# A change to a kernel

A Trainium2 kernel in raw Bass. Each change is traced through the code before it is run; then its result is given, and at the end why.

## The inputs

From the reference program:

~~~python
kernel_name = 'mk_adj_resnorm_d1_adj_128_1341cc'
_drawn_inputs = setup_inputs
def setup_inputs(seed: int = 0):
    np.random.seed(seed)
    _w = jnp.asarray
    def _rec_inputs():
        import jax
        import jax.numpy as jnp
        _gk = jax.random.key(seed)
        x = -0.000929 + 1 * jax.random.normal(jax.random.fold_in(_gk, 1), (8192, 128), jnp.float32)
        _a = jax.random.bernoulli(jax.random.fold_in(_gk, 2), 0.00390625, (8192, 8192))
        _a = jnp.logical_or(_a, jnp.swapaxes(_a, -1, -2))
        _a = jnp.logical_or(_a, jnp.eye(8192, dtype=bool))
        adj = _a.astype(jnp.int32)
        return x, adj
    x, adj = _rec_inputs()
    def _L0_gnn_setup():
        import jax, jax.numpy as jnp
        import numpy as np
        N = 8192
        IN = 128
        OUT = 128
        THR = 0.0001
        ALPHA = 0.2
        NEG = -1000000000.0
        key = jax.random.key(seed)
        k1, k2, k3, k4 = jax.random.split(key, 4)
        inp = jax.random.normal(k1, (N, IN), jnp.float32)
        W = jax.random.normal(k2, (IN, OUT), jnp.float32) * (1.414 * np.sqrt(2.0 / (IN + OUT)))
        a = jax.random.normal(k3, (2 * OUT, 1), jnp.float32) * (1.414 * np.sqrt(2.0 / (2 * OUT + 1)))
        adj = jax.random.randint(k4, (N, N), 0, 2, jnp.int32)
        return {'input': inp, 'W': W, 'a': a, 'adj': adj, 'M': N}
    _L0_gnn_all = _L0_gnn_setup()
    _L0_gnn_in = {k: v for k, v in _L0_gnn_all.items() if k in ('W', 'a', )}
    del _L0_gnn_all
    return {
        "x": x,
        "adj": adj,
        "L0_gnn_W": _L0_gnn_in["W"],
        "L0_gnn_a": _L0_gnn_in["a"],
    }
def setup_inputs(seed=0):
    import zlib
    import numpy as np
    out = dict(_drawn_inputs(seed))
    spreads = {}
    factors = {}
    for name, (base, spread) in spreads.items():
        noise = np.random.default_rng([zlib.crc32(name.encode()), seed]).standard_normal(out[name].shape)
        drawn = base * np.exp(spread * noise) if base else spread * noise
        out[name] = jnp.asarray(drawn.astype(out[name].dtype))
    for name, factor in factors.items():
        out[name] = (out[name] * factor).astype(out[name].dtype)
    return out
~~~

## The kernel

This version passes the check below. Lines that stand in the diff are not repeated here, as marked.

~~~python
# ... lines 1 to 7 stand in the diff
    AX = mybir.AxisListType
    N, F = x.shape
    P = 128
    NT = N // P
    CH = 2048
    NCH = N // CH
    GB = 8
    GC = GB * P
    NG = N // GC
    GPC = CH // GC
    NTR = 2
    AHEAD = 3
    NPT = 4
# ... lines 21 to 30 stand in the diff
    with ctx:
        def sb(name, shape, dt=fp32):
            return ctx.enter_context(nc.sbuf_tensor(name, shape, dt))
# ... lines 34 to 46 stand in the diff
        adj_sb = sb("adj_sb", [P, NCH, CH], i32)
# ... lines 48 to 83 stand in the diff
        consts_ready = sem("consts_ready")
        weights_loaded = sem("weights_loaded")
        WT_done = sem("WT_done")
# ... lines 87 to 112 stand in the diff
        thr_done = sem("thr_done")
        tr_done = sem("tr_done")
        evac_done = sem("evac_done")
        mm_done = sem("mm_done")
        g_ready = sem("g_ready")
        neg_ready = sem("neg_ready")
        eneg_ready = sem("eneg_ready")
        xres_loaded = [sem(f"xres_loaded{i}") for i in range(2)]
        y_link = sem("y_link")
# ... lines 122 to 130 stand in the diff
            for semaphore, value in waits:
                eng.wait_ge(semaphore, value)
            eng.sem_inc(passed, 1)
        def slots(eng, slot, last_lag, ahead=0, head=4):
            def straight(k):
                slot(k, k % 2, lambda lag: 0 <= k - lag < NT)
            for k in range(head):
                straight(k)
            with eng.Fori(head // 2, NT // 2 - ahead) as i:
                for u in range(2):
                    slot(i * 2 + u, u, lambda lag: True)
            for k in range(NT - 2 * ahead, NT + last_lag):
                straight(k)
        @block.sync
        def _(sp):
# ... lines 146 to 265 stand in the diff
                for u in range(2):
                    first(i * 2 + u, u, False)
            def relu(k, u, c):
# ... lines 269 to 277 stand in the diff
                nc.scalar.activation(pc, pc, ACT.Exp, bias=shift[:, u:u + 1],
                                     accum_out=sum_c[:, u, c:c + 1]).then_inc(exp_done, 1)
            def evac(k, g):
                n = k * NG + g
                act.wait_ge(tr_done, n + 1)
# ... lines 283 to 288 stand in the diff
                    act.wait_ge(rowmax_ready, k + 1)
                    nc.scalar.mul(shift[:, u:u + 1], row_max[:, u:u + 1], -1.0).then_inc(shift_ready, 1)
                    act.wait_ge(shift_ready, k + 1)
                    exp(k, u, 0)
                for c in range(NCH):
                    if live(0) and c + 1 < NCH:
                        exp(k, u, c + 1)
                    if live(1):
                        for g in range(c * GPC, (c + 1) * GPC):
# ... lines 298 to 351 stand in the diff
                    for c in range(NCH):
# ... lines 353 to 358 stand in the diff
                            accum_out=n_inv[:, u, c:c + 1]).then_inc(adj_used, 1)
                        wait_apart(dve, (adj_used, n + 1), (relu_done, n + 1))
                        nc.vector.tensor_tensor_reduce(
                            out=p_sb[:, u, cols], in0=p_sb[:, u, cols], in1=w_sb[:, c % 2, :],
                            scale=BIG, scalar=-4.0 * BIG, op0=ALU.subtract, op1=ALU.max,
                            accum_out=max_c[:, u, c:c + 1]).then_inc(masked_ready, 1)
# ... lines 365 to 372 stand in the diff
                        nc.vector.scalar_tensor_tensor(out=pc, in0=pc, scalar=stats[:, v, 1:2], in1=pc,
                                                       op0=ALU.is_ge, op1=ALU.mult).then_inc(thr_done, 1)
                        if c == 0:
# ... lines 376 to 434 stand in the diff
                    if g % GPC == 0:
                        pe.wait_ge(thr_done, k * NCH + (g // GPC + 1))
                    if not peeled or n >= NTR:
                        pe.wait_ge(evac_done, n + (1 - NTR))
                    for b in range(GB):
                        at = g * GC + b * P
                        last = nc.tensor.transpose(tr_ps[g % NTR][:, b * P:(b + 1) * P],
                                                   p_sb[:, u, at:at + P], ident[:, :])
                    last.then_inc(tr_done, 1)
                def products(g):
                    pe.wait_ge(evac_done, k * NG + (g + 1))
                    if g == 0 and (not peeled or k >= 2):
                        pe.wait_ge(g_ready, k - 1)
                    for b in range(GB):
                        j = g * GB + b
                        last = nc.tensor.matmul(acc_ps[u][:, 0:F], pT[:, g % NPT, b * P:(b + 1) * P],
                                                h_sb[:, j, :], start=(j == 0), stop=(j == NT - 1))
                    last.then_inc(mm_done, 1)
                for g in range(NG + AHEAD):
                    if g < NG:
                        transposes(g)
                    if g >= AHEAD:
                        products(g - AHEAD)
            for k in range(2):
                tile(k, k, True)
            with pe.Fori(1, NT // 2) as i:
                for u in range(2):
                    tile(i * 2 + u, u, False)
_INS = ["x", "adj", "L0_gnn_W", "L0_gnn_a"]
def kernel(**inputs):
    import numpy as _np
    import concourse.bacc as _bacc
    from concourse import mybir as _mybir
    from concourse.bass_utils import run_bass_kernel_spmd as _run
    nc = _bacc.Bacc("TRN2", target_bir_lowering=False, num_devices=1)
    arrays, args = {}, []
    for name in _INS:
        array = _np.ascontiguousarray(inputs[name])
        arrays[f"in_{name}"] = array
# ... lines 474 to 480 stand in the diff
~~~

## The check

Each version is built for the chip and then run in the instruction-level simulator with its race detector on. The run must end, and the outputs must be finite and agree with the reference within bounds. A version can fail by a data race, a semaphore race, a deadlock, NaN or inf, wrong values, a read of memory that it has not written, or a refusal by the build. The simulator fills memory that was never written with NaN and refuses most reads of bytes that still belong to an earlier tile. The race detector takes semaphore waits and drains, with what follows from them, as order. Queue order serves between TensorE's matmuls and transposes, except in the row-tile case below; on another engine it does not order a compute instruction's write after an earlier compute instruction's read, whatever the distance. It also counts as data races, when nothing orders them, two engines on one PSUM bank and 32-partition quadrant, reads included; two matmuls from different row tiles of one tiling mode into one bank and quadrant; and two Pool instructions in which different Q7 cores both read or both write the same 16 partitions, the cores being counted from each operand's start partition. A wait on an engine's compute instruction covers its earlier compute instructions. Most reads of SBUF or PSUM bytes last written under another tensor's name are refused, padding included.

## Change 1, to the kernel above

~~~diff
--- before.py
+++ after.py
@@ -1,7 +1,7 @@
 import concourse.bass as bass
 from concourse import mybir
 from contextlib import ExitStack
-def graph_attention_layer(nc, x, adj, W, a, out):
+def graph_attention_layer(nc, x, adj, W, a, q_dram, out):
     fp32, u8, i32 = mybir.dt.float32, mybir.dt.uint8, mybir.dt.int32
     ALU = mybir.AluOpType
     ACT = mybir.ActivationFunctionType
@@ -21,10 +21,12 @@
     XB = 4
     XC = XB * P
     NX = NT // XB
+    NXB = 4
     ALPHA, THR, EPS = 0.2, 1e-4, 1e-5
     BIG = float(2 ** 60)
     x_tiles = x.rearrange("(t p) f -> t p f", p=P)
     x_steps = x.rearrange("(s t p) f -> s p t f", t=XB, p=P)
+    q_flat = q_dram.rearrange("t p -> (t p)")
     adj_tiles = adj.rearrange("(t p) n -> t p n", p=P)
     out_tiles = out.rearrange("(t p) f -> t p f", p=P)
     ctx = ExitStack()
@@ -34,13 +36,11 @@
         def sem(name):
             return ctx.enter_context(nc.semaphore(name))
         ident = sb("ident", [P, P])
-        ones = sb("ones", [P, P])
+        ones = sb("ones", [1, P])
         W_sb = sb("W_sb", [P, F])
         WT_sb = sb("WT_sb", [P, P])
         a3 = sb("a3", [P, 3])
         Wa = sb("Wa", [P, 3])
-        Wdst = sb("Wdst", [P, P])
-        Wsum = sb("Wsum", [P, P])
         h_sb = sb("h_sb", [P, NT, F])
         s_col = sb("s_col", [P, NT, 3])
         q_row = sb("q_row", [P, N])
@@ -48,36 +48,38 @@
         w_sb = sb("w_sb", [P, 2, CH])
         p_sb = sb("p_sb", [P, 2, N])
         pT = sb("pT", [P, NPT, GC])
-        x_in = pT[:, 0, :].rearrange("p (s t f) -> p s t f", s=2, t=XB)
-        xT = pT[:, 1, :].rearrange("p (s c) -> p s c", s=2)
+        xT = pT[:, 0, :].rearrange("p (s c) -> p s c", s=2)
+        x_in = p_sb[:, 1, 0:NXB * XC].rearrange("p (s t f) -> p s t f", s=NXB, t=XB)
         n_inv = sb("n_inv", [P, 2, NCH])
-        q_min = sb("q_min", [P, NX])
+        d_max = sb("d_max", [P, 2])
         K_sb = sb("K_sb", [P, 2])
+        q_col = sb("q_col", [P, NT])
+        qT_sb = sb("qT_sb", [NT, P])
         r_bias = sb("r_bias", [P, NT])
         max_c = sb("max_c", [P, 2, NCH])
         row_max = sb("row_max", [P, 2])
         shift = sb("shift", [P, 2])
-        dead_row = p_sb[:, 1, :]
         sum_c = sb("sum_c", [P, 2, NCH])
-        stats = sb("stats", [P, 2, 4])
+        stats = sb("stats", [P, 2, 3])
+        addends = sb("addends", [P, 2, 3, NCH])
         gate = sb("gate", [P, 2, 3])
         g_sb = sb("g_sb", [P, 2, F])
         neg = sb("neg", [P, 2, F])
         e_neg = sb("e_neg", [P, 2, F])
         x_res = sb("x_res", [P, 2, F])
         y_sb = sb("y_sb", [P, 2, F])
-        elu = sb("elu", [P, F])
+        rest = sb("rest", [P, 2, F])
         moments = sb("moments", [P, 2, 6])
-        eps = sb("eps", [P, 1])
-        ln = sb("ln", [P, 2, 6])
-        rs = sb("rs", [P, 2, 3])
+        consts = sb("consts", [P, 4])
+        ln = sb("ln", [P, 2, 2])
+        rs = sb("rs", [P, 2, 7])
         o_sb = sb("o_sb", [P, 2, F])
         tr_ps = [ctx.enter_context(nc.psum_tensor(f"tr_ps{i}", [P, GC], fp32)) for i in range(NTR)]
         acc_ps = [ctx.enter_context(nc.psum_tensor(f"acc_ps{i}", [P, 512], fp32)) for i in range(2)]
-        h_ps = ctx.enter_context(nc.psum_tensor("h_ps", [P, 512], fp32))
-        s_ps = ctx.enter_context(nc.psum_tensor("s_ps", [P, 512], fp32))
-        xT_ps, d_ps = tr_ps[0][:, 0:512], tr_ps[0][:, 512:1024]
-        sum_ps = tr_ps[1][:, 0:512]
+        h_ps = [ctx.enter_context(nc.psum_tensor(f"h_ps{i}", [P, 512], fp32)) for i in range(2)]
+        xT_ps = [tr_ps[i][:, 0:512] for i in range(2)]
+        s_ps = [tr_ps[i][:, 512:512 + 3 * XB] for i in range(2)]
+        k_ps = acc_ps[1]
         w_ps = acc_ps[0]
         passed = sem("passed")
         consts_zeroed = sem("consts_zeroed")
@@ -87,26 +89,30 @@
         WT_copied = sem("WT_copied")
         Wa_done = sem("Wa_done")
         Wa_copied = sem("Wa_copied")
-        W_ready = sem("W_ready")
-        xin_loaded = [sem(f"xin_loaded{i}") for i in range(2)]
+        x_loaded = [sem(f"x_loaded{i}") for i in range(NXB)]
         xT_done = sem("xT_done")
         xT_copied = sem("xT_copied")
         first_mm = sem("first_mm")
-        rows_copied = sem("rows_copied")
         h_copied = sem("h_copied")
         adj_loaded = [sem(f"adj_loaded{c}") for c in range(NCH)]
         adj_used = sem("adj_used")
         inv_ready = sem("inv_ready")
         masked_ready = sem("masked_ready")
         rowmax_ready = sem("rowmax_ready")
-        qmin_done = sem("qmin_done")
+        dmax_done = sem("dmax_done")
+        dmaxT_done = sem("dmaxT_done")
+        dtop_done = sem("dtop_done")
+        dtop_spread = sem("dtop_spread")
         K_ready = sem("K_ready")
-        q_ready = sem("q_ready")
+        q_link = sem("q_link")
+        qT_done = sem("qT_done")
+        qT_copied = sem("qT_copied")
+        q_stored = sem("q_stored")
+        q_loaded = [sem(f"q_loaded{c}") for c in range(NCH)]
         bias_ready = sem("bias_ready")
         shift_ready = sem("shift_ready")
         relu_done = sem("relu_done")
         exp_done = sem("exp_done")
-        stats_link = sem("stats_link")
         stats_ready = sem("stats_ready")
         gate_link = sem("gate_link")
         gate_ready = sem("gate_ready")
@@ -122,9 +128,9 @@
         y_ready = sem("y_ready")
         moments_ready = sem("moments_ready")
         var_ready = sem("var_ready")
-        log_ready = sem("log_ready")
+        root_link = sem("root_link")
         rs_ready = sem("rs_ready")
-        out_link = sem("out_link")
+        out_ready = sem("out_ready")
         out_stored = [sem(f"out_stored{i}") for i in range(2)]
         block = ctx.enter_context(nc.Block())
         def wait_apart(eng, *waits):
@@ -146,120 +152,99 @@
             sp.dma_start(W_sb[:, :], W).then_inc(weights_loaded, 16)
             sp.dma_start(a3[:, 0:1], a[0:F, :]).then_inc(weights_loaded, 16)
             sp.dma_start(a3[:, 1:2], a[F:2 * F, :]).then_inc(weights_loaded, 16)
-            for s in range(2):
-                sp.dma_start(x_in[:, s, :, :], x_steps[s]).then_inc(xin_loaded[s], 16)
+            for s in range(NXB):
+                sp.dma_start(x_in[:, s, :, :], x_steps[s]).then_inc(x_loaded[s], 16)
+            with sp.Fori(1, NX // NXB) as i:
+                for b in range(NXB):
+                    sp.wait_ge(xT_done, i * NXB + (b + 1 - NXB))
+                    sp.dma_start(x_in[:, b, :, :], x_steps[bass.ds(i * NXB + b, 1)]
+                                 .rearrange("s p t f -> p (s t) f")).then_inc(x_loaded[b], 16)
             for c in range(NCH):
                 sp.dma_start(adj_sb[:, c, :], adj_tiles[0, :, c * CH:(c + 1) * CH])\
                   .then_inc(adj_loaded[c], 16)
-            with sp.Fori(1, NX // 2) as i:
-                for u in range(2):
-                    sp.wait_ge(xT_done, i * 2 + (u - 1))
-                    sp.dma_start(x_in[:, u, :, :], x_steps[bass.ds(i * 2 + u, 1)].rearrange("s p t f -> p (s t) f"))\
-                      .then_inc(xin_loaded[u], 16)
-            with sp.Fori(1, NT) as k:
+            sp.wait_ge(qT_copied, 1)
+            sp.dma_start(q_dram, qT_sb[:, :]).then_inc(q_stored, 16)
+            sp.wait_ge(q_stored, 16)
+            for c in range(NCH):
+                sp.dma_start(q_row[:, c * CH:(c + 1) * CH],
+                             q_flat[c * CH:(c + 1) * CH].partition_broadcast(P))\
+                  .then_inc(q_loaded[c], 16)
+            def slot(k, u, live):
+                v = 1 - u
                 for c in range(NCH):
-                    sp.wait_ge(adj_used, k * NCH + (c + 1 - NCH))
-                    sp.dma_start(adj_sb[:, c, :],
-                                 adj_tiles[bass.ds(k, 1), :, c * CH:(c + 1) * CH]
-                                 .rearrange("t p n -> (t p) n"))\
-                      .then_inc(adj_loaded[c], 16)
+                    if live(0) and not (isinstance(k, int) and k == 0):
+                        sp.wait_ge(adj_used, k * NCH + (c + 1 - NCH))
+                        sp.dma_start(adj_sb[:, c, :],
+                                     adj_tiles[bass.ds(k, 1), :, c * CH:(c + 1) * CH]
+                                     .rearrange("t p n -> (t p) n"))\
+                          .then_inc(adj_loaded[c], 16)
+                    if c == 0 and live(3):
+                        if not isinstance(k, int) or k >= 5:
+                            sp.wait_ge(y_ready, k - 4)
+                        sp.dma_start(x_res[:, v, :], x_tiles[bass.ds(k - 3, 1)]
+                                     .rearrange("t p f -> (t p) f")).then_inc(xres_loaded[v], 16)
+                    if c == 1 and live(6):
+                        sp.wait_ge(out_ready, k - 5)
+                        sp.dma_start(out_tiles[bass.ds(k - 6, 1)].rearrange("t p f -> (t p) f"),
+                                     o_sb[:, u, :]).then_inc(out_stored[u], 16)
+            slots(sp, slot, 6, head=6)
+            for u in range(2):
+                sp.wait_ge(out_stored[u], 16 * (NT // 2))
         @block.gpsimd
         def _(pool):
             nc.gpsimd.memset(ident[:, :], 0.0).then_inc(consts_zeroed, 1)
             nc.gpsimd.memset(ones[:, :], 1.0).then_inc(consts_ready, 1)
             nc.gpsimd.memset(a3[:, 2:3], 1.0).then_inc(consts_ready, 1)
-            nc.gpsimd.memset(eps[:, :], EPS).then_inc(consts_ready, 1)
+            for i, value in enumerate((EPS, -EPS / 2, 1.5, float(CH))):
+                nc.gpsimd.memset(consts[:, i:i + 1], value).then_inc(consts_ready, 1)
             pool.wait_ge(consts_zeroed, 1)
             nc.gpsimd.affine_select(out=ident[:, :], in_=ident[:, :], compare_op=ALU.not_equal,
                                     fill=1.0, base=0, pattern=[[-1, P]], channel_multiplier=1)\
               .then_inc(consts_ready, 1)
             def slot(k, u, live):
                 v = 1 - u
-                if live(0):
-                    pool.wait_ge(exp_done, (k + 1) * NCH)
-                    nc.gpsimd.tensor_tensor(sum_c[:, u, 0:2], sum_c[:, u, 0:2], sum_c[:, u, 2:4],
-                                            ALU.add).then_inc(stats_link, 1)
-                    nc.gpsimd.tensor_tensor(n_inv[:, u, 0:2], n_inv[:, u, 0:2], n_inv[:, u, 2:4],
-                                            ALU.add).then_inc(stats_link, 1)
-                    pool.wait_ge(stats_link, k * 4 + 2)
-                    nc.gpsimd.tensor_tensor(stats[:, u, 0:1], sum_c[:, u, 0:1], sum_c[:, u, 1:2],
-                                            ALU.add).then_inc(stats_link, 1)
-                    nc.gpsimd.tensor_tensor(stats[:, u, 2:3], n_inv[:, u, 0:1], n_inv[:, u, 1:2],
-                                            ALU.add).then_inc(stats_link, 1)
-                    wait_apart(pool, (stats_link, k * 4 + 4))
-                    nc.gpsimd.tensor_scalar(stats[:, u, 3:4], stats[:, u, 2:3], -1.0, float(N),
-                                            ALU.mult, ALU.add).then_inc(stats_ready, 1)
-                    nc.gpsimd.tensor_scalar(stats[:, u, 1:2], stats[:, u, 0:1], THR, 0.0,
-                                            ALU.mult, ALU.add).then_inc(stats_ready, 1)
                 if live(2):
-                    if not isinstance(k, int) or k >= 4:
-                        pool.wait_ge(y_ready, k - 3)
-                    pool.dma_start(x_res[:, u, :], x_tiles[bass.ds(k - 2, 1)]
-                                   .rearrange("t p f -> (t p) f")).then_inc(xres_loaded[u], 16)
                     wait_apart(pool, (g_ready, k - 1))
                     nc.gpsimd.tensor_scalar(neg[:, u, :], g_sb[:, u, :], 0.0, 0.0, ALU.min, ALU.add)\
                       .then_inc(neg_ready, 1)
                 if live(3):
                     j = k - 3
-                    nc.gpsimd.tensor_scalar(elu[:, :], g_sb[:, v, :], 0.0, -1.0, ALU.max, ALU.add)\
-                      .then_inc(y_link, 1)
-                    pool.wait_ge(y_link, j * 2 + 1)
-                    pool.wait_ge(eneg_ready, k - 2)
-                    nc.gpsimd.tensor_tensor(elu[:, :], elu[:, :], e_neg[:, v, :], ALU.add)\
-                      .then_inc(y_link, 1)
-                    pool.wait_ge(y_link, j * 2 + 2)
                     if isinstance(k, int):
                         pool.wait_ge(xres_loaded[v], 16 * (j // 2 + 1))
                     else:
                         pool.wait_ge(xres_loaded[v], (j + (1 if u == 0 else 2)) * 8)
-                    nc.gpsimd.tensor_tensor(y_sb[:, v, :], elu[:, :], x_res[:, v, :], ALU.add)\
+                    pool.wait_ge(eneg_ready, k - 2)
+                    nc.gpsimd.scalar_tensor_tensor(out=rest[:, v, :], in0=x_res[:, v, :], scalar=-1.0,
+                                                   in1=e_neg[:, v, :], op0=ALU.add, op1=ALU.add)\
+                      .then_inc(y_link, 1)
+                    pool.wait_ge(y_link, j + 1)
+                    nc.gpsimd.scalar_tensor_tensor(out=y_sb[:, v, :], in0=g_sb[:, v, :], scalar=0.0,
+                                                   in1=rest[:, v, :], op0=ALU.max, op1=ALU.add)\
                       .then_inc(y_ready, 1)
                 if live(4):
                     j = k - 4
-                    pool.wait_ge(rs_ready, k - 3)
-                    nc.gpsimd.tensor_tensor(ln[:, u, 2:3], rs[:, u, 1:2], rs[:, u, 1:2], ALU.mult)\
-                      .then_inc(out_link, 1)
-                    pool.wait_ge(out_link, j * 5 + 1)
-                    nc.gpsimd.tensor_tensor(ln[:, u, 3:4], ln[:, u, 2:3], rs[:, u, 2:3], ALU.mult)\
-                      .then_inc(out_link, 1)
-                    wait_apart(pool, (out_link, j * 5 + 2))
-                    nc.gpsimd.tensor_scalar(ln[:, u, 4:5], ln[:, u, 3:4], -0.5, 1.5,
-                                            ALU.mult, ALU.add).then_inc(out_link, 1)
-                    pool.wait_ge(out_link, j * 5 + 3)
-                    nc.gpsimd.tensor_tensor(ln[:, u, 5:6], ln[:, u, 4:5], rs[:, u, 1:2], ALU.mult)\
-                      .then_inc(out_link, 1)
                     if not isinstance(k, int):
-                        wait_apart(pool, (out_link, j * 5 + 4), (out_stored[u], (j - u) * 8))
+                        wait_apart(pool, (rs_ready, k - 3), (out_stored[u], (j - u) * 8))
                     else:
-                        pool.wait_ge(out_link, j * 5 + 4)
+                        pool.wait_ge(rs_ready, k - 3)
                         if j >= 2:
                             pool.wait_ge(out_stored[u], 16 * (j // 2))
-                    nc.gpsimd.tensor_scalar(o_sb[:, u, :], y_sb[:, u, :], ln[:, u, 0:1], ln[:, u, 5:6],
-                                            ALU.subtract, ALU.mult).then_inc(out_link, 1)
-                    pool.wait_ge(out_link, j * 5 + 5)
-                    pool.dma_start(out_tiles[bass.ds(j, 1)].rearrange("t p f -> (t p) f"),
-                                   o_sb[:, u, :]).then_inc(out_stored[u], 16)
+                    nc.gpsimd.tensor_scalar(o_sb[:, u, :], y_sb[:, u, :], ln[:, u, 0:1], rs[:, u, 6:7],
+                                            ALU.subtract, ALU.mult).then_inc(out_ready, 1)
             slots(pool, slot, 4, head=6)
-            for u in range(2):
-                pool.wait_ge(out_stored[u], 16 * (NT // 2))
         @block.scalar
         def _(act):
             nc.scalar.preload_act_table_set("natural_log_exp_and_others")
-            act.wait_ge(consts_ready, 4)
+            act.wait_ge(consts_ready, 7)
             act.wait_ge(WT_done, 1)
             nc.scalar.copy(WT_sb[:, :], w_ps[:, 0:P]).then_inc(WT_copied, 1)
             act.wait_ge(Wa_done, 1)
             nc.scalar.copy(Wa[:, :], w_ps[:, 128:131]).then_inc(Wa_copied, 1)
-            act.wait_ge(Wa_copied, 1)
-            nc.scalar.mul(Wdst[:, :], ones[:, :], Wa[:, 1:2]).then_inc(W_ready, 1)
-            nc.scalar.mul(Wsum[:, :], ones[:, :], Wa[:, 2:3]).then_inc(W_ready, 1)
             def first(s, u, peeled):
                 act.wait_ge(xT_done, s + 1)
                 if not peeled:
                     act.wait_ge(first_mm, s - 1)
-                nc.scalar.copy(xT[:, u, :], xT_ps).then_inc(xT_copied, 1)
-                act.wait_ge(first_mm, s + 1)
-                nc.scalar.mul(q_row[:, bass.ds(s * XC, XC)], d_ps, -ALPHA / BIG).then_inc(rows_copied, 1)
+                nc.scalar.copy(xT[:, u, :], xT_ps[u]).then_inc(xT_copied, 1)
             for s in range(2):
                 first(s, s, True)
             with act.Fori(1, NX // 2) as i:
@@ -269,9 +254,9 @@
                 nc.scalar.activation(p_sb[:, u, c * CH:(c + 1) * CH], q_row[:, c * CH:(c + 1) * CH],
                                      ACT.Relu, bias=r_bias[:, bass.ds(k, 1)],
                                      scale=-(1 - ALPHA) / ALPHA).then_inc(relu_done, 1)
-            act.wait_ge(q_ready, NCH)
             act.wait_ge(bias_ready, 1)
             for c in range(NCH):
+                act.wait_ge(q_loaded[c], 16)
                 relu(0, 0, c)
             def exp(k, u, c):
                 pc = p_sb[:, u, c * CH:(c + 1) * CH]
@@ -283,6 +268,11 @@
                 if not isinstance(n, int) or n >= NPT:
                     act.wait_ge(mm_done, n + (1 - NPT))
                 nc.scalar.copy(pT[:, g % NPT, :], tr_ps[g % NTR][:, :]).then_inc(evac_done, 1)
+            def root(u, to, values, function=ACT.Identity, **kw):
+                nc.scalar.activation(rs[:, u, to:to + 1], values, function, **kw).then_inc(root_link, 1)
+            def stat(u, to, values, **kw):
+                nc.scalar.activation(addends[:, u, to, :], values, ACT.Identity,
+                                     accum_out=stats[:, u, to:to + 1], **kw).then_inc(stats_ready, 1)
             def slot(k, u, live):
                 v = 1 - u
                 if live(0):
@@ -298,54 +288,70 @@
                             evac(k - 1, g)
                     if live(-1):
                         relu(k + 1, v, c)
+                    if c == 1 and live(4):
+                        act.wait_ge(var_ready, k - 3)
+                        root(u, 0, ln[:, u, 1:2], bias=consts[:, 0:1])
+                        root(u, 1, ln[:, u, 1:2], scale=-0.5, bias=consts[:, 1:2])
+                    if c == 2 and live(4):
+                        act.wait_ge(root_link, (k - 4) * 6 + 1)
+                        root(u, 2, rs[:, u, 0:1], ACT.Ln)
+                    if c == 3 and live(4):
+                        act.wait_ge(root_link, (k - 4) * 6 + 3)
+                        root(u, 3, rs[:, u, 2:3], ACT.Exp, scale=-0.5)
                 if live(3):
                     act.wait_ge(neg_ready, k - 2)
                     nc.scalar.activation(e_neg[:, v, :], neg[:, v, :], ACT.Exp).then_inc(eneg_ready, 1)
                 if live(4):
-                    act.wait_ge(var_ready, k - 3)
-                    nc.scalar.activation(rs[:, u, 2:3], ln[:, u, 1:2], ACT.Identity, bias=eps[:, :])\
-                      .then_inc(log_ready, 1)
-                    act.wait_ge(log_ready, (k - 4) * 2 + 1)
-                    nc.scalar.activation(rs[:, u, 0:1], rs[:, u, 2:3], ACT.Ln).then_inc(log_ready, 1)
-                    act.wait_ge(log_ready, (k - 3) * 2)
-                    nc.scalar.activation(rs[:, u, 1:2], rs[:, u, 0:1], ACT.Exp, scale=-0.5)\
-                      .then_inc(rs_ready, 1)
+                    act.wait_ge(root_link, (k - 4) * 6 + 4)
+                    root(u, 4, rs[:, u, 3:4], scale=rs[:, u, 3:4])
+                if live(0):
+                    act.wait_ge(exp_done, (k + 1) * NCH)
+                    stat(u, 0, sum_c[:, u, :])
+                    stat(u, 1, sum_c[:, u, :], scale=THR)
+                if live(4):
+                    act.wait_ge(root_link, (k - 4) * 6 + 5)
+                    root(u, 5, rs[:, u, 4:5], scale=rs[:, u, 1:2], bias=consts[:, 2:3])
+                if live(0):
+                    stat(u, 2, n_inv[:, u, :], scale=-1.0, bias=consts[:, 3:4])
+                if live(4):
+                    act.wait_ge(root_link, (k - 3) * 6)
+                    nc.scalar.activation(rs[:, u, 6:7], rs[:, u, 5:6], ACT.Identity,
+                                         scale=rs[:, u, 3:4]).then_inc(rs_ready, 1)
             slots(act, slot, 4, ahead=1)
         @block.vector
         def _(dve):
-            def first(s):
+            def first(s, u):
                 dve.wait_ge(first_mm, s + 1)
                 nc.vector.tensor_copy(h_sb[:, bass.ds(s * XB, XB), :],
-                                      h_ps[:, :].rearrange("p (t f) -> p t f", t=XB)).then_inc(h_copied, 1)
+                                      h_ps[u][:, :].rearrange("p (t f) -> p t f", t=XB)).then_inc(h_copied, 1)
                 nc.vector.tensor_copy(s_col[:, bass.ds(s * XB, XB), :],
-                                      s_ps[:, 0:3 * XB].rearrange("p (t f) -> p t f", t=XB))\
-                  .then_inc(h_copied, 1)
-                nc.vector.tensor_scalar(dead_row[:, bass.ds(s * XC, XC)], sum_ps, 0.0, None,
-                                        ALU.is_equal).then_inc(h_copied, 1)
-                dve.wait_ge(rows_copied, s + 1)
-                nc.vector.tensor_reduce(q_min[:, bass.ds(s, 1)], q_row[:, bass.ds(s * XC, XC)], AX.X,
-                                        ALU.min).then_inc(qmin_done, 1)
-            with dve.Fori(0, NX) as s:
-                first(s)
-            dve.wait_ge(qmin_done, NX)
-            nc.vector.tensor_reduce(K_sb[:, 1:2], q_min[:, :], AX.X, ALU.min).then_inc(K_ready, 1)
-            dve.wait_ge(K_ready, 1)
-            nc.vector.tensor_scalar(K_sb[:, 0:1], K_sb[:, 1:2], -1.0, None, ALU.mult).then_inc(K_ready, 1)
+                                      s_ps[u].rearrange("p (t f) -> p t f", t=XB)).then_inc(h_copied, 1)
+            with dve.Fori(0, NX // 2) as i:
+                for u in range(2):
+                    first(i * 2 + u, u)
+            dve.wait_ge(h_copied, NX * 2)
+            nc.vector.tensor_reduce(d_max[:, 0:1], s_col[:, :, 1:2].rearrange("p t a -> p (t a)"),
+                                    AX.X, ALU.max).then_inc(dmax_done, 1)
+            dve.wait_ge(dmaxT_done, 1)
+            nc.vector.tensor_reduce(d_max[0:1, 1:2], k_ps[0:1, 0:P], AX.X, ALU.max).then_inc(dtop_done, 1)
+            dve.wait_ge(dtop_spread, 1)
+            nc.vector.tensor_scalar(K_sb[:, 0:1], k_ps[:, P:P + 1], ALPHA / BIG, None, ALU.mult)\
+              .then_inc(K_ready, 1)
+            nc.vector.tensor_scalar(K_sb[:, 1:2], k_ps[:, P:P + 1], (1 - ALPHA) / BIG, None, ALU.mult)\
+              .then_inc(K_ready, 1)
             dve.wait_ge(K_ready, 2)
-            nc.vector.tensor_scalar(K_sb[:, 1:2], K_sb[:, 0:1], (1 - ALPHA) / ALPHA, None,
-                                    ALU.mult).then_inc(K_ready, 1)
-            dve.wait_ge(h_copied, NX * 3)
-            for c in range(NCH):
-                cols = slice(c * CH, (c + 1) * CH)
-                nc.vector.scalar_tensor_tensor(out=q_row[:, cols], in0=q_row[:, cols],
-                                               scalar=K_sb[:, 0:1], in1=dead_row[:, cols],
-                                               op0=ALU.add, op1=ALU.max).then_inc(q_ready, 1)
-            dve.wait_ge(K_ready, 3)
+            nc.vector.tensor_scalar(q_col[:, :], s_col[:, :, 1:2].rearrange("p t a -> p (t a)"),
+                                    -ALPHA / BIG, K_sb[:, 0:1], ALU.mult, ALU.add).then_inc(q_link, 1)
+            dve.wait_ge(q_link, 1)
+            nc.vector.scalar_tensor_tensor(out=q_col[:, :],
+                                           in0=s_col[:, :, 2:3].rearrange("p t a -> p (t a)"),
+                                           scalar=0.0, in1=q_col[:, :],
+                                           op0=ALU.is_equal, op1=ALU.max).then_inc(q_link, 1)
             nc.vector.tensor_scalar(r_bias[:, :], s_col[:, :, 0:1].rearrange("p t a -> p (t a)"),
                                     (1 - ALPHA) / BIG, K_sb[:, 1:2], ALU.mult, ALU.add)\
               .then_inc(bias_ready, 1)
-            dve.wait_ge(q_ready, NCH)
-            dve.wait_ge(bias_ready, 1)
+            dve.wait_ge(qT_done, 1)
+            nc.vector.tensor_copy(qT_sb[:, :], k_ps[0:NT, 2 * P:3 * P]).then_inc(qT_copied, 1)
             def slot(k, u, live):
                 v = 1 - u
                 if live(0):
@@ -353,6 +359,8 @@
                         n = k * NCH + c
                         cols = slice(c * CH, (c + 1) * CH)
                         dve.wait_ge(adj_loaded[c], (k + 1) * 16)
+                        if isinstance(k, int) and k == 0:
+                            dve.wait_ge(q_loaded[c], 16)
                         nc.vector.scalar_tensor_tensor(
                             out=w_sb[:, c % 2, :], in0=adj_sb[:, c, :], scalar=0.0,
                             in1=q_row[:, cols], op0=ALU.is_le, op1=ALU.max,
@@ -365,8 +373,11 @@
                     dve.wait_ge(masked_ready, (k + 1) * NCH)
                     nc.vector.tensor_reduce(row_max[:, u:u + 1], max_c[:, u, :], AX.X, ALU.max)\
                       .then_inc(rowmax_ready, 1)
+                if live(4):
+                    dve.wait_ge(y_ready, k - 3)
+                    nc.vector.bn_stats(moments[:, u, :], y_sb[:, u, :]).then_inc(moments_ready, 1)
                 if live(1):
-                    dve.wait_ge(stats_ready, k * 2)
+                    dve.wait_ge(stats_ready, k * 3)
                     nc.vector.reciprocal(gate[:, v, 0:1], stats[:, v, 0:1]).then_inc(gate_link, 1)
                     for c in range(NCH):
                         pc = p_sb[:, v, c * CH:(c + 1) * CH]
@@ -376,59 +387,69 @@
                             dve.wait_ge(gate_link, k * 2 - 1)
                             nc.vector.scalar_tensor_tensor(
                                 out=gate[:, v, 1:2], in0=gate[:, v, 0:1], scalar=THR,
-                                in1=stats[:, v, 3:4], op0=ALU.is_gt, op1=ALU.mult).then_inc(gate_link, 1)
+                                in1=stats[:, v, 2:3], op0=ALU.is_gt, op1=ALU.mult).then_inc(gate_link, 1)
                         if c == 1:
                             dve.wait_ge(gate_link, k * 2)
                             nc.vector.tensor_tensor(gate[:, v, 2:3], gate[:, v, 1:2], gate[:, v, 0:1],
                                                     ALU.mult).then_inc(gate_ready, 1)
+                if live(4):
+                    wait_apart(dve, (moments_ready, k - 3))
+                    nc.vector.bn_aggr(ln[:, u, 0:2], moments[:, u, :]).then_inc(var_ready, 1)
                 if live(2):
                     dve.wait_ge(mm_done, (k - 1) * NG)
                     dve.wait_ge(gate_ready, k - 1)
                     if not isinstance(k, int) or k >= 4:
-                        dve.wait_ge(y_link, (k - 3) * 2)
+                        dve.wait_ge(y_ready, k - 3)
                     nc.vector.scalar_tensor_tensor(
                         out=g_sb[:, u, :], in0=acc_ps[u][:, 0:F], scalar=gate[:, u, 2:3],
                         in1=h_sb[:, bass.ds(k - 2, 1), :].rearrange("p a f -> p (a f)"),
                         op0=ALU.mult, op1=ALU.add).then_inc(g_ready, 1)
-                if live(4):
-                    dve.wait_ge(y_ready, k - 3)
-                    nc.vector.bn_stats(moments[:, u, :], y_sb[:, u, :]).then_inc(moments_ready, 1)
-                    wait_apart(dve, (moments_ready, k - 3))
-                    nc.vector.bn_aggr(ln[:, u, 0:2], moments[:, u, :]).then_inc(var_ready, 1)
             slots(dve, slot, 4)
         @block.tensor
         def _(pe):
-            pe.wait_ge(consts_ready, 4)
+            pe.wait_ge(consts_ready, 7)
             pe.wait_ge(weights_loaded, 48)
             nc.tensor.transpose(w_ps[:, 0:P], W_sb[:, :], ident[:, :]).then_inc(WT_done, 1)
             pe.wait_ge(WT_copied, 1)
             nc.tensor.matmul(w_ps[:, 128:131], WT_sb[:, :], a3[:, :], start=True, stop=True)\
               .then_inc(Wa_done, 1)
-            pe.wait_ge(W_ready, 2)
-            def first(s, u, peeled):
-                pe.wait_ge(xin_loaded[u], 16 if peeled else (s - u) * 8 + 16)
-                if not peeled or s >= 1:
+            pe.wait_ge(Wa_copied, 1)
+            def first(s, b, loads):
+                u = b % 2
+                pe.wait_ge(x_loaded[b], loads * 16)
+                if not isinstance(s, int) or s >= 2:
+                    pe.wait_ge(xT_copied, s - 1)
+                for t in range(XB):
+                    last = nc.tensor.transpose(xT_ps[u][:, t * P:(t + 1) * P],
+                                               x_in[:, b, t, :], ident[:, :])
+                last.then_inc(xT_done, 1)
+                if not isinstance(s, int) or s >= 1:
                     pe.wait_ge(xT_copied, s)
-                for t in range(XB):
-                    last = nc.tensor.transpose(xT_ps[:, t * P:(t + 1) * P], x_in[:, u, t, :], ident[:, :])
-                last.then_inc(xT_done, 1)
-                pe.wait_ge(xT_copied, s + 1)
-                if not peeled or s >= 1:
-                    pe.wait_ge(rows_copied, s)
-                    pe.wait_ge(h_copied, s * 3)
+                    if not isinstance(s, int) or s >= 3:
+                        pe.wait_ge(h_copied, (s - 2) * 2)
+                    products_of_x(1 - u)
+            def products_of_x(u):
                 for t in range(XB):
                     xt = xT[:, u, t * P:(t + 1) * P]
-                    nc.tensor.matmul(h_ps[:, t * P:(t + 1) * P], xt, W_sb[:, :], start=True, stop=True)
-                    nc.tensor.matmul(s_ps[:, 3 * t:3 * t + 3], xt, Wa[:, :], start=True, stop=True)
-                nc.tensor.matmul(sum_ps, Wsum[:, :], xT[:, u, :], start=True, stop=True)
-                nc.tensor.matmul(d_ps, Wdst[:, :], xT[:, u, :], start=True, stop=True).then_inc(first_mm, 1)
-            for s in range(2):
-                first(s, s, True)
-            with pe.Fori(1, NX // 2) as i:
-                for u in range(2):
-                    first(i * 2 + u, u, False)
-            pe.wait_ge(h_copied, NX * 3)
-            pe.wait_ge(rows_copied, NX)
+                    nc.tensor.matmul(h_ps[u][:, t * P:(t + 1) * P], xt, W_sb[:, :], start=True, stop=True)
+                    last = nc.tensor.matmul(s_ps[u][:, 3 * t:3 * t + 3], xt, Wa[:, :],
+                                            start=True, stop=True)
+                last.then_inc(first_mm, 1)
+            for s in range(NXB):
+                first(s, s, 1)
+            with pe.Fori(1, NX // NXB) as i:
+                for b in range(NXB):
+                    first(i * NXB + b, b, i + 1)
+            pe.wait_ge(xT_copied, NX)
+            pe.wait_ge(h_copied, (NX - 2) * 2)
+            products_of_x((NX - 1) % 2)
+            pe.wait_ge(dmax_done, 1)
+            nc.tensor.transpose(k_ps[0:1, 0:P], d_max[:, 0:1], ident[:, :]).then_inc(dmaxT_done, 1)
+            pe.wait_ge(dtop_done, 1)
+            nc.tensor.matmul(k_ps[:, P:P + 1], ones[:, :], d_max[0:1, 1:2], start=True, stop=True)\
+              .then_inc(dtop_spread, 1)
+            pe.wait_ge(q_link, 2)
+            nc.tensor.transpose(k_ps[0:NT, 2 * P:3 * P], q_col[:, :], ident[:, :]).then_inc(qT_done, 1)
             def tile(k, u, peeled):
                 def transposes(g):
                     n = k * NG + g
@@ -474,7 +495,8 @@
         args.append(nc.dram_tensor(f"in_{name}", array.shape, _mybir.dt.from_np(array.dtype),
                                    kind="ExternalInput").ap())
     shape = inputs["x"].shape
+    q_dram = nc.dram_tensor("q_dram", (shape[0] // 128, 128), _mybir.dt.float32).ap()
     out = nc.dram_tensor("out_dram", shape, _mybir.dt.float32, kind="ExternalOutput").ap()
-    graph_attention_layer(nc, *args, out)
+    graph_attention_layer(nc, *args, q_dram, out)
     r = _run(nc, [arrays], core_ids=[0])
     return r.results[0]["out_dram"]
~~~

### Trace

1. The diff, hunk by hunk.
 - Signature and setup: adds `q_dram`, `NXB = 4`, `q_flat`.
 - Tensors: `ones` becomes [1, P]. `Wdst`, `Wsum`, `q_min`, `elu`, `eps` go. `x_in` moves to `p_sb[:, 1, 0:2048]` and `xT` to `pT[:, 0]`. New: `d_max`, `q_col`, `qT_sb`, `addends`, `rest`, `consts`. `stats`, `ln`, `rs` are resized.
 - PSUM: `h_ps`, `xT_ps`, `s_ps` are doubled, `k_ps = acc_ps[1]`.
 - Semaphores: `x_loaded[4]`, `dmax_done`, `dmaxT_done`, `dtop_*`, `q_link`, `qT_*`, `q_stored`, `q_loaded`, `root_link`, `out_ready`.
 - SP: x ring, q through DRAM, slots carrying adj, x_res and out DMAs.
 - Pool: statistics and Newton step leave, y becomes two fused ops.
 - Scalar: `root` and `stat` arrive.
 - Vector: new K and q prologue, `bn_stats` and `bn_aggr` move earlier.
 - PE: skewed prologue and three small k_ps operations.

2. Space. Large tensors per partition: h_sb, q_row, adj_sb 98304; s_col 768; w_sb 16384; p_sb 65536; pT 16384: 197376. ident, ones, W_sb, WT_sb 2048. Seven [P, 2, F] tensors 7168. q_col, qT_sb, r_bias 1024. That is 207616. Small ones: a3, Wa 24; n_inv, max_c, sum_c 96; d_max, K_sb, row_max, shift 32; stats 24, addends 96, gate 24, moments 48, consts 16, ln 16, rs 56: 432. Total 208048 against about 208 KiB, so about 4,800 bytes remain, enough for small paddings. PSUM: tr_ps 4 banks, acc_ps 2, h_ps 2: exactly 8.

3. x ring. `sp.wait_ge(xT_done, i * NXB + (b + 1 - NXB))`: i=1, b=0 gives 1 (step 0 transposed); i=3, b=3 gives 12 (step 11), before step 15 lands in slot 3. PE waits `loads * 16` with loads = i+1: 32, 48, 64. Each slot has its own semaphore and one DMA in flight, so no partial counts mix.

4. PE prologue. Step s transposes into tr_ps[u] bank 0 after `xT_copied >= s-1`, so step s-2 was read. It then does the products of s-1 into h_ps[1-u] and bank 1 of tr_ps[1-u]. Their previous content is step s-3, and `(s - 2) * 2` covers its two copies; at s=3 that is 2. The scalar engine reads bank 0 of the other tr_ps and the vector engine reads h_ps and s_ps of the other parity, so no bank is shared. Can this block? Copy s waits `first_mm >= s-1`, which is the products of s-2, issued in PE step s-1: no cycle. The tail waits 16 and 28, then `products_of_x(1)`. Good.

5. k_ps. The transpose of d_max[:, 0:1] fills [0:1, 0:128]; the reduce after `dmaxT_done` writes d_max[0:1, 1:2]. The matmul K=1, M=128, N=1 waits `dtop_done` and fills column 128 on all partitions. Both K ops read after `dtop_spread`. The transpose [128,64] to [64,128] waits `q_link >= 2`, behind `K_ready >= 2`. The copy to qT_sb waits `qT_done`. PE and vector alternate in the bank. The start flag clears bits and not data, as the Trainium skill's PSUM page says, so nothing read is lost. The next writer of acc_ps[1], tile 1, comes behind `thr_done`, which covers the copy.

6. Values. q = -A/BIG·d + A/BIG·dmax, the old q minus its minimum; `is_equal` then `max` gives 1 for dead rows and clamps a tiny negative rounding to 0. r_bias uses (1-A)/BIG·dmax, equal to the old K. q_dram[t, p] flattens to t·128+p, the node order. The load waits `q_stored` 16. Scalar waits `q_loaded[c]` before relu(0,0,c), vector at k=0. Both readers are covered.

7. Aliases. x_in lies under relu(1,1,0): scalar has waited q_loaded, which follows all PE transposes. xT lies under evac of pT slot 0: `tr_done` covers PE's earlier reads. Both views keep their tensor's name.

8. SP slots. x_res tile k-3 goes to v = (k-3)%2 after `y_ready >= k-4`, which is tile k-5, the prior user. Pool's count for k=6: j=3, (3+1)*8 = 32, the second load of slot 1. Out: `out_ready >= k-5` is tile k-6; the last is k=69, tile 63. Pool waits `(j-u)*8`: j=2 gives 16. `out_stored` has one DMA outstanding per slot.

9. Deadlock? SP slot k stalls adj chunks 2 and 3 until out tile k-6, computed in Pool slot k-2 after scalar slot k-2, neither needing adj k. Vector slot k waits `y_ready k-3`, made in Pool slot k-1 from scalar slot k-1's e_neg and behind the wait for vector slot k-1's g. Scalar slot k at c=1 waits `var_ready k-3`: bn_aggr in vector slot k, behind the threshold ops, which need `stats_ready k*3` from scalar slot k-1. bn_aggr precedes the `mm_done` wait, which needs only evac(k-2) of scalar slot k-1. Pool slot k's out_stored wait needs SP slot k's store, whose out_ready came in Pool slot k-2. No cycle.

10. Newton. Six root increments a tile: waits +1, +3, +4, +5, +6. r² · (-v/2 - eps/2) + 1.5, times r, is the previous step. The c=3 and later waits name the very producers. ln, rs and moments reuse two tiles later: Pool's output op of tile k-6 in slot k-2 precedes its y op in slot k-1, whose `y_ready` the vector engine waited, then `var_ready` to scalar. Covered.

11. Is Pool's y_sb write in slot k ordered after its own read of the same half in slot k-1? neg_ready k-2 and g_ready k-1 do not cover that read. `pool.wait_ge(y_link, j + 1)` waits on the rest op, issued after that read, and by the check's rule covers earlier Pool instructions. That closes it. rest itself: its earlier reader is tile k-5's y, covered by the x_res load's `y_ready` wait, in the tail too.

12. Statistics. stat 2 sums four times (2048 - n) = 8192 - n; gate reads stats 2:3, threshold 1:2. n_inv and stats overwrites are two tiles later: vector slot k+1 waited `stats_ready (k+1)*3`, scalar then `rowmax_ready k+3`. The same chain orders sum_c, addends, shift and max_c. w_sb halves stay ordered by the `adj_used` wait.

13. Constants: ones, a3, four consts and affine_select make 7, as waited. Pool operands are all SBUF; the Trainium skill does not say that the fused op is barred on Pool. The default kind of `q_dram` is not printed.

14. Weighing: no fault found. The riskiest access is Pool's y_sb rewrite, closed by the y_link wait; small doubt stays over builder legality. The forecast is a pass.

Verdict before the run: it passes the check (chance of passing: 85 in 100).

### Result

The version was refused by the build.

~~~text
ValueError: I-309: Engine Pool is invalid for TensorScalarPtr instruction. Must be DVE. A scalar_tensor_tensor runs only on the Vector engine (DVE), and the compiler refuses the program. Use nc.vector.scalar_tensor_tensor
  line 234, in _: slots(pool, slot, 4, head=6)
  line 144, in slots: straight(k)
  line 142, in straight: slot(k, k % 2, lambda lag: 0 <= k - lag < NT)
  line 217, in slot: nc.gpsimd.scalar_tensor_tensor(out=rest[:, v, :], in0=x_res[:, v, :], scalar=-1.0,
~~~

## Trying a fix

The message, I-309, refuses the Pool instruction that writes `rest[:, v, :]` at line 217 of slot: a `scalar_tensor_tensor` runs only on the Vector engine. Change 1 brought it in when it fused the three Pool steps for y into two. The next Pool instruction, which writes `y_sb[:, v, :]` from `g_sb` and `rest`, makes the same slip and would be refused next. A repair has to form max(g, 0) - 1 + e_neg + x_res from forms that Pool already builds here, `tensor_scalar` and `tensor_tensor`. That takes three instructions, so `y_link` must count two a tile. The double-buffered `rest` and the rest of the schedule can stay. Moving the two fused ops to Vector would instead alter Vector's order and the same-engine waits around `y_sb`, so splitting them on Pool is the smaller cure.

~~~diff
--- before.py
+++ after.py
@@ -214,11 +214,12 @@
                     else:
                         pool.wait_ge(xres_loaded[v], (j + (1 if u == 0 else 2)) * 8)
-                    pool.wait_ge(eneg_ready, k - 2)
-                    nc.gpsimd.scalar_tensor_tensor(out=rest[:, v, :], in0=x_res[:, v, :], scalar=-1.0,
-                                                   in1=e_neg[:, v, :], op0=ALU.add, op1=ALU.add)\
+                    wait_apart(pool, (eneg_ready, k - 2))
+                    nc.gpsimd.tensor_scalar(rest[:, v, :], g_sb[:, v, :], 0.0, -1.0, ALU.max, ALU.add)\
                       .then_inc(y_link, 1)
-                    pool.wait_ge(y_link, j + 1)
-                    nc.gpsimd.scalar_tensor_tensor(out=y_sb[:, v, :], in0=g_sb[:, v, :], scalar=0.0,
-                                                   in1=rest[:, v, :], op0=ALU.max, op1=ALU.add)\
+                    pool.wait_ge(y_link, j * 2 + 1)
+                    nc.gpsimd.tensor_tensor(rest[:, v, :], rest[:, v, :], e_neg[:, v, :], ALU.add)\
+                      .then_inc(y_link, 1)
+                    pool.wait_ge(y_link, j * 2 + 2)
+                    nc.gpsimd.tensor_tensor(y_sb[:, v, :], rest[:, v, :], x_res[:, v, :], ALU.add)\
                       .then_inc(y_ready, 1)
                 if live(4):
~~~

Both refused instructions give way to forms the passing kernel built on Pool. `y_link` rises by two a tile and no other engine waits on it. The `xres_loaded` wait still orders the rewrite of `rest` after its old reader, the two `y_link` waits order the chain, and the second covers Pool's earlier read of `y_sb`. No space is added. The risk left is a fault that the refusal hid, in the DRAM round trip, the new prologue or the activations. Chance of passing: 77 in 100.

The patched version passed the check.

The run confirms that the build accepts y made from one `tensor_scalar` and two `tensor_tensor` on Pool, and that the checker passes the whole version; it was not run on a chip. The patch cures the fault. It gives up the fusion of the y step into two instructions and keeps the rest of the change. That the second fused op alone would be refused, and that `wait_apart` is needed there, no run tested separately.

## Why change 1 failed

The deciding rule comes from the build's message: a `scalar_tensor_tensor` is accepted on the Vector engine alone. The refusal names the engine and the instruction, so where the operands lie, their shape and their dtype do not enter. Before the change the first kernel met the rule, since every `scalar_tensor_tensor` in it was issued through `nc.vector`, and Pool made y with `tensor_scalar` and `tensor_tensor`.

On a chip. The build refuses this version, so no program exists and nothing reaches a chip.

The trace in hindsight. Step 13 went wrong. It looked at operand memory ("Pool operands are all SBUF") and then took the lack of a known bar as support for the fused op on Pool. Step 14 kept only "small doubt" over the builder.

The printed code gave the signal, though not the rule. In the first kernel every `scalar_tensor_tensor` is on `nc.vector`, while Pool makes y in three instructions. The two calls in the change are the first of their form on `nc.gpsimd`, so they were the riskiest new instructions.

Step 11 analysed ordering around ops that cannot be built, and step 14 ranked that `y_sb` rewrite as the riskiest access. The ordering itself survives in the patched version: the second `y_link` wait, now `j * 2 + 2`, stands before the write of `y_sb` and covers Pool's earlier read of it.

Step 2's total of 208048 bytes recounts correctly. Step 10's reading of the waits from c=3 on holds too: `(k - 4) * 6 + 3` names the Ln op, the third increment.

To carry over. When a change moves or fuses arithmetic onto Pool, check each instruction form against the engines that accept it: `scalar_tensor_tensor` builds only on the Vector engine, whatever its operands. A form that a kernel has so far issued on one engine only needs positive support before it is trusted on another.
